# A change to a kernel

A Trainium2 kernel in Tile for eight cores. Each change is traced through the code before it is run; then its result is given, and at the end why.

## The inputs

From the reference program:

~~~python
kernel_name = 'mk_seq_preln_d1_jaxref_r8_a9350a'
~~~

The reference program's inputs, by name, type and shape, before any split over the cores:

~~~text
L0_attn_x: bfloat16 [1, 2048, 128]
L0_attn_Wq: bfloat16 [128, 1024]
L0_attn_bq: bfloat16 [1024]
L0_attn_Wk: bfloat16 [128, 1024]
L0_attn_bk: bfloat16 [1024]
L0_attn_Wv: bfloat16 [128, 1024]
L0_attn_bv: bfloat16 [1024]
L0_attn_Wo: bfloat16 [1024, 128]
L0_attn_bo: bfloat16 [128]
L0_ffn_gate_w: bfloat16 [128, 8]
L0_ffn_w1: bfloat16 [8, 128, 512]
L0_ffn_b1: bfloat16 [8, 512]
L0_ffn_w2: bfloat16 [8, 512, 128]
L0_ffn_b2: bfloat16 [8, 128]
~~~

## The kernel

This version passes the check below.

~~~python
import math
import ml_dtypes
import numpy as np
from concourse import mybir
import concourse.bass as bass
ACT = mybir.ActivationFunctionType
OP = mybir.AluOpType
BF = mybir.dt.bfloat16
F32 = mybir.dt.float32
U32 = mybir.dt.uint32
ENG = mybir.EngineType
GROUPS = [list(range(8))]
ALL = ("core_a", "core_b", "hbm")
def input_shard_spec():
    return {
        "L0_attn_x": (None, ALL, None),
        "L0_ffn_w1": (ALL, None, None),
        "L0_ffn_b1": (ALL, None),
    }
def _tables():
    a = np.arange(2048, dtype=np.float64) * (math.pi / 4096.0)
    cos, tan = np.cos(a), np.tan(a)
    col = np.zeros((8, 128, 6), np.float32)
    row = np.zeros((8, 128, 512), ml_dtypes.bfloat16)
    for r in range(8):
        for t in range(2):
            s = slice(r * 256 + t * 128, r * 256 + t * 128 + 128)
            col[r, :, t] = cos[s]
            col[r, :, 2 + t] = tan[s]
            col[r, :, 4 + t] = 1e-6 / cos[s]
            ratio = 1.0 + tan[s][:, None] * tan[s][None, :]
            row[r, :, 256 + 128 * t:384 + 128 * t] = np.triu(ratio).astype(ml_dtypes.bfloat16)
        row[r, :, 0:256] = tan[r * 256:r * 256 + 256].astype(ml_dtypes.bfloat16)[None, :]
    eye = np.eye(128, dtype=np.float32)
    fold = np.zeros((128, 256), np.float32)
    fold[:, 0:128] = eye - 1.0 / 128.0
    fold[0, 128:256] = 1.0 / 128.0
    return col, row, eye.astype(ml_dtypes.bfloat16), fold.astype(ml_dtypes.bfloat16), eye
def kernel(tc, ins, outs):
    nc = tc.nc
    out = outs[0]
    col_np, row_np, id_np, fold_np, eye_np = _tables()
    col_d = nc.inline_tensor(col_np, name="tab_col")
    row_d = nc.inline_tensor(row_np, name="tab_row")
    id_d = nc.inline_tensor(id_np, name="tab_id")
    fold_d = nc.inline_tensor(fold_np, name="tab_fold")
    eye_d = nc.inline_tensor(eye_np, name="tab_eye")
    order = {ENG.PE, ENG.Activation, ENG.DVE, ENG.Pool, ENG.SP}
    with tc.sbuf_pool(name="sb", bufs=1) as sb, tc.sbuf_pool(name="rot", bufs=4) as rot, \
            tc.psum_pool(name="ps", bufs=1) as psp, tc.manual_schedule(engines=order):
        A0, A1, B0, B1, C0, C1, W0, W1 = range(8)
        gen = [0]
        def bank(b, dtype=F32, shape=None):
            gen[0] += 1
            shape = shape or [128, 1024 if dtype == BF else 512]
            return psp.tile(shape, dtype, name=f"ps{gen[0]}", offset=2048 * b)
        def tl(shape, dtype, name):
            return sb.tile(shape, dtype, name=name)
        def mm(o, lhsT, rhs, start):
            return nc.tensor.matmul(o, lhsT=lhsT, rhs=rhs, start=start, stop=True, skip_group_check=True)
        rc = tl([128, 8, 130], BF, "rc")
        pr_sb = tl([128, 8, 130], BF, "pr_sb")
        w1a = tl([128, 8, 512], BF, "w1a")
        every = [tl([32, 8, 4, 128], BF, f"every{t}") for t in range(2)]
        bkv = tl([128, 512], BF, "bkv")
        nc.gpsimd.memset(bkv[:].bitcast(U32), 0)
        wz = tl([128, 512], BF, "wz")
        nc.vector.memset(wz[:].bitcast(U32), 0)
        mhalf = tl([128, 1], F32, "mhalf")
        nc.vector.memset(mhalf[:], -0.5)
        vcs = [tl([128, 16, 130], BF, f"vcs{t}") for t in range(2)]
        for t in range(2):
            nc.vector.memset(vcs[t][:, :, 64:65], 1.0)
        bp = tl([128, 768], BF, "bp")
        nc.gpsimd.memset(bp[:].bitcast(U32), 0)
        bqp, b1p, b2p = bp[:, 0:128], bp[:, 128:640], bp[:, 640:768]
        pf = tl([128, 8, 130], BF, "pf")
        nc.gpsimd.memset(pf[:, 0, :].bitcast(U32), 0)
        combT = [tl([128, 128], BF, f"combT{t}") for t in range(2)]
        for t in range(2):
            nc.gpsimd.memset(combT[t][:].bitcast(U32), 0)
        def load(eng, shape, dtype, name, src, dst=None):
            t = tl(shape, dtype, name) if dst is None else None
            eng.dma_start(out=t[:] if dst is None else dst, in_=src)
            return t
        x_sb = load(nc.sync, [128, 2, 128], BF, "x_sb", ins["L0_attn_x"][0].rearrange("(t p) d -> p t d", p=128))
        wk = load(nc.scalar, [128, 1024], BF, "wk", ins["L0_attn_Wk"][:, :])
        ident = load(nc.sync, [128, 128], BF, "ident", id_d[:, :])
        load(nc.sync, None, None, None, ins["L0_attn_bk"].ap().rearrange("(a b) -> a b", a=2), bkv[0:2, :])
        wv = load(nc.sync, [128, 1024], BF, "wv", ins["L0_attn_Wv"][:, :])
        pid = nc.scalar.partition_id()
        col = load(nc.scalar, [128, 6], F32, "col", col_d[bass.ds(pid, 1), :, :].squeeze(0))
        bvb = load(nc.sync, [128, 1024], BF, "bvb", ins["L0_attn_bv"][:].unsqueeze(0).broadcast_to((128, 1024)))
        wq = load(nc.sync, [128, 1024], BF, "wq", ins["L0_attn_Wq"][:, :])
        load(nc.sync, None, None, None, ins["L0_attn_bq"].ap().rearrange("(a b) -> a b", a=8), bqp[0:8, :])
        w1o = load(nc.sync, [128, 512], BF, "w1o", ins["L0_ffn_w1"][0])
        load(nc.sync, None, None, None, ins["L0_ffn_b1"][:, :], b1p[0:1, :])
        fold = load(nc.sync, [128, 256], BF, "fold", fold_d[:, :])
        bob = load(nc.sync, [128, 128], BF, "bob", ins["L0_attn_bo"][:].unsqueeze(0).broadcast_to((128, 128)))
        gwb = load(nc.sync, [128, 8], BF, "gwb", ins["L0_ffn_gate_w"][:, :])
        eye = load(nc.sync, [128, 128], F32, "eye", eye_d[:, :])
        load(nc.sync, None, None, None, ins["L0_ffn_b2"][:, :], b2p[0:8, :])
        wo = load(nc.sync, [128, 8, 128], BF, "wo", ins["L0_attn_Wo"].ap().rearrange("(c p) d -> p c d", c=8))
        w2 = tl([128, 8, 4, 128], BF, "w2")
        def load_w2(q):
            s = slice(4 * q, 4 * q + 4)
            nc.sync.dma_start(out=w2[:, s, :, :], in_=ins["L0_ffn_w2"][s].rearrange("e (p c) d -> p e c d", c=4))
        warm = tl([128, 1], F32, "warm")
        nc.scalar.activation(warm[:], mhalf[:], ACT.Gelu)
        row = load(nc.scalar, [128, 512], BF, "row", row_d[bass.ds(pid, 1), :, :].squeeze(0))
        def sel(r, n=128):
            return ident[:, r:r + 1].broadcast_to((128, n))
        dummy = bank(C1)
        for i in range(8):
            mm(dummy[:], wz[:, 0:128], wz[:], True)
        def keep_warm(b, n):
            d = bank(b)
            for i in range(n):
                mm(d[:, 0:256], wz[:, 0:128], wz[:, 0:256], True)
        cc_ctx = tc.collective(replica_groups=GROUPS, sems=5,
                               shared_outs=[rc[:], pr_sb[:], w1a[:], every[0][:], every[1][:]])
        with cc_ctx as cc:
            sem_rc, sem_pr, sem_w1, sem_o0, sem_o1 = cc.sems
            xn = tl([128, 2, 128], BF, "xn")
            xnT = tl([128, 256], BF, "xnT")
            stt = tl([128, 2, 2, 6], F32, "stt")
            mv = tl([128, 2, 2, 2], F32, "mv")
            rs = tl([128, 2, 2], F32, "rs")
            def ln_stats(src, k, t):
                nc.vector.bn_stats(out=stt[:, k, t, :], in_=src)
                nc.vector.bn_aggr(out=mv[:, k, t, :], in_=stt[:, k, t, :])
                nc.vector.tensor_scalar(out=rs[:, k, t:t + 1], in0=mv[:, k, t, 1:2], scalar1=1e-5, scalar2=None, op0=OP.add)
                nc.gpsimd.tensor_tensor(out=rs[:, k, t:t + 1], in0=rs[:, k, t:t + 1], in1=mhalf[:], op=OP.pow)
            def ln_apply(dst, src, k, t):
                nc.vector.tensor_scalar(out=dst, in0=src, scalar1=mv[:, k, t, 0:1], scalar2=rs[:, k, t:t + 1],
                                        op0=OP.subtract, op1=OP.mult)
            for t in range(2):
                ln_stats(x_sb[:, t, :], 0, t)
            kvp = {}
            kvb = {(0, 0, 0): A0, (0, 0, 1): A1, (0, 1, 0): B0, (0, 1, 1): B1,
                   (1, 0, 0): C0, (1, 0, 1): C1, (1, 1, 0): W0, (1, 1, 1): W1}
            def kv_bias(t, kv, h):
                kvp[t, kv, h] = bank(kvb[t, kv, h])
                if kv == 0:
                    mm(kvp[t, kv, h][:], sel(h), bkv[:], True)
            kp = [tl([128, 1024], BF, f"kp{t}") for t in range(2)]
            def vcopy(o, i):
                nc.vector.tensor_copy(out=o, in_=i)
            def kv_mm(t, kv, h):
                ps = kvp[t, kv, h]
                s = slice(512 * h, 512 * h + 512)
                mm(ps[:], xnT[:, 128 * t:128 * t + 128], (wk, wv)[kv][:, s], kv == 1)
                if kv == 0:
                    nc.scalar.activation(kp[t][:, s], ps[:], ACT.Relu, scale=col[:, t:t + 1])
                else:
                    nc.vector.tensor_tensor(out=vcs[t][:, 8 * h:8 * h + 8, 0:64], in0=ps[:].rearrange("p (h d) -> p h d", d=64),
                                            in1=bvb[:, s].rearrange("p (h d) -> p h d", d=64), op=OP.add)
            def v_tan(t, hs=slice(0, 16)):
                nc.vector.tensor_scalar(out=vcs[t][:, hs, 65:130], in0=vcs[t][:, hs, 0:65], scalar1=col[:, 2 + t:3 + t],
                                        scalar2=None, op0=OP.mult)
            def x_tr(t):
                xt = bank((W0, W1)[t], BF)
                nc.tensor.transpose(xt[:, 0:128], xn[:, t, :], ident[:])
                (nc.scalar.copy if t else vcopy)(xnT[:, 128 * t:128 * t + 128], xt[:, 0:128])
            ln_apply(xn[:, 0, :], x_sb[:, 0, :], 0, 0)
            x_tr(0)
            kv_bias(0, 0, 0)
            ln_apply(xn[:, 1, :], x_sb[:, 1, :], 0, 1)
            kv_bias(0, 1, 0)
            kv_mm(0, 1, 0)
            x_tr(1)
            kv_mm(0, 0, 0)
            for t, kv, h in ((0, 1, 1), (0, 0, 1), (1, 1, 0), (1, 0, 0), (1, 1, 1), (1, 0, 1)):
                kv_bias(t, kv, h)
                kv_mm(t, kv, h)
            for h, n in ((0, 8), (8, 4)):
                nc.gpsimd.tensor_tensor(out=vcs[0][:, h:h + n, 65:130], in0=vcs[0][:, h:h + n, 0:65],
                                        in1=col[:, 2:3].unsqueeze(2).broadcast_to((128, n, 65)), op=OP.mult)
            v_tan(1, slice(0, 8))
            v_tan(0, slice(12, 16))
            v_tan(1, slice(8, 16))
            qT = tl([128, 8, 256], BF, "qT")
            qt = tl([128, 8, 256], BF, "qt")
            kT = [tl([128, 8, 128], BF, f"kT{t}") for t in range(2)]
            def q_bias(g, ps):
                mm(ps[:], bqp, ident[:, 2 * g:2 * g + 2].unsqueeze(2).broadcast_to((128, 2, 256)), True)
            bqc = tl([128, 8], F32, "bqc")
            def bq_tr(ps):
                nc.tensor.transpose(ps[:, 0:128], bqp, ident[:])
                nc.scalar.copy(bqc[:], ps[:, 0:8])
            def q_mm(g, ps, first=False):
                for i in range(2):
                    pr = 2 * g + i
                    mm(ps[:, 256 * i:256 * i + 256], wq[:, 128 * pr:128 * pr + 128], xnT[:], first and i == 0)
            def q_act(g, ps):
                nc.scalar.activation(qT[:, 2 * g:2 * g + 2, :], ps[:].rearrange("p (a b) -> p a b", a=2), ACT.Relu)
            def q_pair(pr, ps, dve=False):
                i = ps[:, 256 * (pr % 2):256 * (pr % 2) + 256]
                if dve:
                    nc.vector.tensor_scalar(out=qT[:, pr, :], in0=i, scalar1=bqc[:, pr:pr + 1], scalar2=0.0,
                                            op0=OP.add, op1=OP.max)
                else:
                    nc.scalar.activation(qT[:, pr, :], i, ACT.Relu, bias=bqc[:, pr:pr + 1])
            def q_tan(eng, g):
                s = slice(2 * g, 2 * g + 2)
                eng.tensor_tensor(out=qt[:, s, :], in0=qT[:, s, :],
                                        in1=row[:, 0:256].unsqueeze(1).broadcast_to((128, 2, 256)), op=OP.mult)
            def qp_tan(pr):
                nc.gpsimd.tensor_tensor(out=qt[:, pr, :], in0=qT[:, pr, :], in1=row[:, 0:256], op=OP.mult)
            def k_tr(t, ps):
                for pr in range(8):
                    nc.tensor.transpose(ps[:, 128 * pr:128 * pr + 128], kp[t][:, 128 * pr:128 * pr + 128], ident[:])
            def k_half(h, copy):
                copy(kT[1][:, 4 * h:4 * h + 4, :], ktb[:, 512 * h:512 * h + 512].rearrange("p (a b) -> p a b", a=4))
            def k_copy(t, ps):
                nc.vector.tensor_copy(out=kT[t][:], in_=ps[:].rearrange("p (a b) -> p a b", a=8))
            st_all = tl([128, 8, 130], BF, "st_all")
            st_0 = tl([128, 8, 130], BF, "st_0")
            def st_mm(t, prs, ps, first):
                for i, pr in enumerate(prs):
                    for par in range(2):
                        h = 2 * pr + par
                        mm(ps[64 * par:64 * par + 64, i * 130:i * 130 + 130], kp[t][:, 64 * h:64 * h + 64],
                           vcs[t][:, h, :], first and i == 0)
            def st_copy(dst, prs, ps, copy):
                n = len(prs)
                copy(dst[:, prs[0]:prs[0] + n, :], ps[:, 0:130 * n].rearrange("p (a f) -> p a f", f=130))
            quarter = [range(2 * g, 2 * g + 2) for g in range(4)]
            third = [range(0, 3), range(3, 6), range(6, 8)]
            sbank = [bank(B0), bank(B1), bank(W0), bank(W1)]
            qb = [bank(A0)]
            for t, gs in ((0, (0, 1, 2)), (None, ()), (1, (0, 1)), (0, (3,)), (1, (2, 3))):
                for g in gs:
                    st_mm(t, quarter[g], sbank[g], t == 0)
                if t == 1:
                    for g in gs:
                        st_copy(st_all, quarter[g], sbank[g], nc.scalar.copy if g % 2 else vcopy)
                if t is None:
                    bq_tr(bank(A1, BF))
                    q_mm(0, qb[0], True)
                    q_pair(0, qb[0])
                    qp_tan(0)
            q_pair(1, qb[0])
            inc_rc = cc.remote_dma_broadcast_einops(rc[:], st_all[:], remote_sem=sem_rc, rearrange="R p S f -> S p R f")
            cc.wait_inc(sem_rc, inc_rc, acquire=[rc[:]])
            qp_tan(1)
            nc.vector.memset(w2[0:1, 0:4, 0, 0:1], 0.0)
            load_w2(0)
            qb += [bank(A1), bank(C1), bank(A0)]
            q_mm(1, qb[1], True)
            for pr in (2, 3):
                q_pair(pr, qb[1], True)
            q_tan(nc.gpsimd, 1)
            ktb = bank(C0, BF)
            k_tr(0, ktb)
            k_copy(0, ktb)
            q_bias(2, qb[2])
            q_mm(2, qb[2])
            q_act(2, qb[2])
            q_tan(nc.gpsimd, 2)
            q_bias(3, qb[3])
            q_mm(3, qb[3])
            q_act(3, qb[3])
            q_tan(nc.gpsimd, 3)
            w1f = tl([128, 512], BF, "w1f")
            o_t = {}
            def o_banks(t, h):
                o_t[t, h] = bank(((A0, C0), (B0, C0))[t][h], F32, [128, 2, 512])
            row_mask = [row[:, 256 + 128 * t:384 + 128 * t] for t in range(2)]
            sms = {}
            def sc_mm(t, quad, ps):
                for i in range(4):
                    pr = 4 * quad + i
                    for par in range(2):
                        r = slice(64 * par, 64 * par + 64)
                        mm(ps[par][:, 128 * i:128 * i + 128], kT[t][r, pr, :], qT[r, pr, 128 * t:128 * t + 128], True)
            raws = {}
            def sc_raw(t, quad, ps, pars=(0, 1)):
                for par in pars:
                    raw = raws[t, quad, par] = rot.tile([128, 4, 128], BF, name="sraw")
                    nc.scalar.copy(raw[:], ps[par][:].rearrange("p (a b) -> p a b", a=4))
            def sc_half(t, quad, par, b):
                ps = bank(b)
                r = slice(64 * par, 64 * par + 64)
                for i in range(4):
                    pr = 4 * quad + i
                    mm(ps[:, 128 * i:128 * i + 128], kT[t][r, pr, :], qT[r, pr, 128 * t:128 * t + 128], True)
                return ps
            def sc_mul(t, quad, pool=(), pars=(0, 1)):
                for par in pars:
                    sm = sms[t, quad, par] = rot.tile([128, 4, 128], BF, name="smask")
                    (nc.gpsimd if par in pool else nc.vector).tensor_tensor(
                        out=sm[:], in0=raws[t, quad, par][:], in1=row_mask[t].unsqueeze(1).broadcast_to((128, 4, 128)),
                        op=OP.mult)
            def sc_direct(t, quad, par, ps, half):
                if half == 0:
                    sms[t, quad, par] = rot.tile([128, 4, 128], BF, name="smask")
                nc.vector.tensor_tensor(out=sms[t, quad, par][:, 2 * half:2 * half + 2, :],
                                        in0=ps[:, 256 * half:256 * half + 256].rearrange("p (a b) -> p a b", a=2),
                                        in1=row_mask[t].unsqueeze(1).broadcast_to((128, 2, 128)), op=OP.mult)
            def sc_mask(t, quad, ps, pool=(), pars=(0, 1)):
                for par in pars:
                    sc_raw(t, quad, ps, (par,))
                    sc_mul(t, quad, pool, (par,))
            started = set()
            def o_mm(t, pr, par, lhsT, rhs):
                k = t, pr // 4, par
                mm(o_t[t, pr // 4][:, par, 65 * (pr % 4):65 * (pr % 4) + 65], lhsT, rhs, k not in started)
                started.add(k)
            def intra(t, prs):
                for pr in prs:
                    quad, i = divmod(pr, 4)
                    for par in range(2):
                        o_mm(t, pr, par, sms[t, quad, par][:, i, :], vcs[t][:, 2 * pr + par, 0:65])
            def inter(t, st, prs):
                ts = slice(128 * t, 128 * t + 128)
                for pr in prs:
                    for qq, f in ((qT, 0), (qt, 65)):
                        for par in range(2):
                            r = slice(64 * par, 64 * par + 64)
                            o_mm(t, pr, par, qq[r, pr, ts], st[r, pr, f:f + 65])
            sc0 = [bank(W0), bank(W1)]
            sc_mm(0, 0, sc0)
            sc_raw(0, 0, sc0)
            fb = bank(C1)
            mm(fb[:], fold[:, 0:128], w1o[:], True)
            mm(fb[:], fold[:, 128:256], b1p, False)
            sc1 = [bank(B0), bank(B1)]
            sc_mm(0, 1, sc1)
            nc.vector.tensor_tensor(out=rc[:, 1:6:2, :], in0=rc[:, 0:5:2, :], in1=rc[:, 1:6:2, :], op=OP.add)
            nc.vector.tensor_tensor(out=pf[:, 3:5, :], in0=rc[:, 1:2, :].broadcast_to((128, 2, 130)), in1=rc[:, 2:4, :], op=OP.add)
            nc.vector.tensor_tensor(out=rc[:, 6, :], in0=rc[:, 5, :], in1=rc[:, 6, :], op=OP.add)
            nc.vector.tensor_copy(out=pf[:, 1:3, :], in_=rc[:, 0:2, :])
            nc.vector.tensor_tensor(out=pf[:, 5:8, :], in0=pf[:, 4:5, :].broadcast_to((128, 3, 130)), in1=rc[:, 4:7, :], op=OP.add)
            nc.vector.memset(w2[0:1, 4:8, 0, 0:1], 0.0)
            load_w2(1)
            inc_pr = cc.remote_dma_broadcast_einops(pr_sb[:], pf[:], remote_sem=sem_pr, rearrange="R p S f -> S p R f")
            cc.wait_inc(sem_pr, inc_pr, acquire=[pr_sb[:]])
            sc_raw(0, 1, sc1)
            ktb = bank(W0, BF)
            k_tr(1, ktb)
            sc_mul(0, 0)
            k_half(0, vcopy)
            sc_mul(0, 1)
            nc.scalar.copy(w1f[:], fb[:])
            inc_w1 = cc.remote_dma_broadcast_einops(w1a[:], w1f[:], remote_sem=sem_w1, repeat="R p f -> S p R f")
            cc.wait_inc(sem_w1, inc_w1, acquire=[w1a[:]])
            o_banks(0, 0)
            o_banks(0, 1)
            stb = [bank(W1), bank(B0), bank(B1)]
            for g in range(2):
                st_mm(0, third[g], stb[g], True)
                st_copy(st_0, third[g], stb[g], nc.scalar.copy)
            intra(0, range(4))
            inter(0, pr_sb, range(8))
            intra(0, range(4, 8))
            k_half(1, nc.scalar.copy)
            st_mm(0, third[2], stb[2], True)
            st_copy(st_0, third[2], stb[2], nc.scalar.copy)
            sc10 = [sc_half(1, 0, 0, W0), sc_half(1, 0, 1, W1)]
            gw = tl([128, 8], F32, "gw")
            nc.gpsimd.tensor_copy(out=gw[:], in_=gwb[:])
            o_sb = [tl([128, 16, 64], BF, f"o_sb{t}") for t in range(2)]
            den = [tl([128, 16], F32, f"den{t}") for t in range(2)]
            def n_max(t, h):
                nc.vector.tensor_scalar(out=den[t][:].rearrange("p (b a) -> p b a", b=2)[:, :, 4 * h:4 * h + 4],
                                        in0=o_t[t, h][:, :, 0:260].rearrange("p b (a f) -> p b a f", f=65)[:, :, :, 64],
                                        scalar1=col[:, 4 + t:5 + t], scalar2=None, op0=OP.max)
            def n_rec(t, h):
                d = den[t][:].rearrange("p (b a) -> p b a", b=2)[:, :, 4 * h:4 * h + 4]
                nc.vector.reciprocal(d, d)
            def n_part(t, h, a0=0, a1=4):
                nc.vector.tensor_tensor(out=o_sb[t][:, 8 * h + 2 * a0:8 * h + 2 * a1, :].rearrange("p (a b) d -> p b a d", b=2),
                                        in0=o_t[t, h][:, :, 0:260].rearrange("p b (a f) -> p b a f", f=65)[:, :, a0:a1, 0:64],
                                        in1=den[t][:].rearrange("p (b a) -> p b a", b=2)[:, :, 4 * h + a0:4 * h + a1]
                                        .unsqueeze(3).broadcast_to((128, 2, a1 - a0, 64)), op=OP.mult)
            oT = [tl([128, 8, 128], BF, f"oT{t}") for t in range(2)]
            pb = {}
            def tr_o(t, hf):
                of = o_sb[t][:].rearrange("p h d -> p (h d)")
                pb[t, hf] = bank(((A0, C0), (B0, C0))[t][hf], BF)
                for i in range(4):
                    c = 4 * hf + i
                    nc.tensor.transpose(pb[t, hf][:, 128 * i:128 * i + 128], of[:, 128 * c:128 * c + 128], ident[:])
            def cp_o(t, hf):
                (vcopy if hf else nc.scalar.copy)(oT[t][:, 4 * hf:4 * hf + 4, :],
                                                  pb[t, hf][:, 0:512].rearrange("p (a b) -> p a b", a=4))
            def tr_q(t, q, b):
                of = o_sb[t][:].rearrange("p h d -> p (h d)")
                pb[t, q] = bank(b, BF)
                for i in range(2):
                    c = 2 * q + i
                    nc.tensor.transpose(pb[t, q][:, 128 * i:128 * i + 128], of[:, 128 * c:128 * c + 128], ident[:])
            def cp_q(t, q, copy):
                copy(oT[t][:, 2 * q:2 * q + 2, :], pb[t, q][:, 0:256].rearrange("p (a b) -> p a b", a=2))
            yp = {}
            def resid(t):
                yp[t] = bank((W0, C1)[t])
                mm(yp[t][:, 0:128], ident[:], x_sb[:, t, :], True)
                mm(yp[t][:, 0:128], ident[:], bob[:], False)
            def wo_mm(t, c0, c1):
                for c in range(c0, c1):
                    mm(yp[t][:, 0:128], oT[t][:, c, :], wo[:, c, :], False)
            yc = tl([128, 2, 128], F32, "yc")
            xn2 = tl([128, 2, 128], BF, "xn2")
            ycT = tl([128, 256], F32, "ycT")
            xnT2 = tl([128, 256], BF, "xnT2")
            top = tl([128, 2, 8], F32, "top")
            df = tl([128, 2, 4], F32, "df")
            comb = tl([128, 2, 8], F32, "comb")
            m12 = tl([128, 2, 2, 8], F32, "m12")
            lg = {}
            def ln2_a(t):
                ln_stats(yp[t][:, 0:128], 1, t)
            def ln2_c(t):
                nc.vector.tensor_scalar(out=yc[:, t, :], in0=yp[t][:, 0:128], scalar1=mv[:, 1, t, 0:1], scalar2=None,
                                        op0=OP.subtract)
            def ln2_b(t):
                nc.vector.tensor_scalar(out=xn2[:, t, :], in0=yc[:, t, :], scalar1=rs[:, 1, t:t + 1], scalar2=None,
                                        op0=OP.mult)
            def ln2_t(t):
                tp = bank((A0, B0)[t], BF)
                nc.tensor.transpose(tp[:, 0:128], xn2[:, t, :], ident[:])
                nc.scalar.activation(xnT2[:, 128 * t:128 * t + 128], tp[:, 0:128], ACT.Copy, bias=1.0)
            def yc_t(t):
                tp = bank((A1, C0)[t])
                nc.tensor.transpose(tp[:, 0:128], yc[:, t, :], eye[:])
                nc.scalar.copy(ycT[:, 128 * t:128 * t + 128], tp[:, 0:128])
            def gate_mm(t):
                lg[t] = bank(C0)[:, 0:8] if t else yp[0][:, 128:136]
                mm(lg[t], ycT[:, 128 * t:128 * t + 128], gw[:], t == 1)
            def gate_x(t):
                nc.vector.max(out=top[:, t, :], in_=lg[t])
            def gate_d(t):
                nc.vector.tensor_scalar(out=df[:, t, 0:1], in0=top[:, t, 0:1], scalar1=top[:, t, 1:2], scalar2=rs[:, 1, t:t + 1],
                                        op0=OP.subtract, op1=OP.mult)
            def gate_t(t):
                nc.scalar.activation(df[:, t, 1:2], df[:, t, 0:1], ACT.Tanh, scale=0.5)
            def gate_b(t):
                nc.vector.tensor_scalar(out=df[:, t, 2:3], in0=df[:, t, 1:2], scalar1=-0.5, scalar2=0.5, op0=OP.mult, op1=OP.add)
                nc.vector.tensor_scalar(out=m12[:, t, 0, :], in0=lg[t], scalar1=top[:, t, 0:1], scalar2=df[:, t, 1:2],
                                        op0=OP.is_equal, op1=OP.mult)
                nc.vector.tensor_scalar(out=m12[:, t, 1, :], in0=lg[t], scalar1=top[:, t, 1:2], scalar2=df[:, t, 2:3],
                                        op0=OP.is_ge, op1=OP.mult)
            def gate_c(t):
                nc.vector.tensor_tensor(out=comb[:, t, :], in0=m12[:, t, 0, :], in1=m12[:, t, 1, :], op=OP.add)
            def b2_tr(t):
                ps = bank((B0, C0)[t])
                nc.tensor.transpose(ps[0:8, 0:128], comb[:, t, :], eye[:])
                nc.vector.tensor_copy(out=combT[t][0:8, :], in_=ps[0:8, 0:128])
            def b2_mm(t):
                mm(yp[t][:, 0:128], combT[t][:], b2p, False)
            def x2_add(t):
                nacc = rot.tile([128, 128], F32, name="acc")[:]
                nc.vector.tensor_tensor(out=nacc, in0=yp[t][:, 0:128], in1=acc[t], op=OP.add)
                acc[t] = nacc
            hsl = {}
            hpl = {}
            acc = {}
            mine = [tl([128, 128], BF, f"mine{t}") for t in range(2)]
            ypl = {}
            def e_h(t, e, gelu=True):
                ps = hpl[t, e] = bank((A0, W1)[e % 2] if 8 * t + e < 4 else (A0, B0, W1)[(8 * t + e - 4) % 3])
                for c in range(4):
                    mm(ps[:, 128 * c:128 * c + 128], w1a[:, e, c::4], xnT2[:, 128 * t:128 * t + 128], True)
                if gelu:
                    e_g(t, e)
            def e_g(t, e):
                hs = rot.tile([128, 4, 128], BF, name="hs")
                nc.scalar.activation(hs[:], hpl[t, e][:].rearrange("p (a b) -> p a b", a=4), ACT.Gelu)
                hsl[t, e] = hs
            def e_y(t, e):
                ps = ypl[t, e] = bank((B1, A1)[e % 2] if 8 * t + e < 6 else (W0, B1, A1)[(8 * t + e) % 3])
                for c in range(4):
                    mm(ps[:, 0:128], hsl[t, e][:, c, :], w2[:, e, c, :], c == 0)
            def e_acc(t, e):
                nacc = mine[t][:] if e == 7 else rot.tile([128, 128], F32, name="acc")[:]
                if t in acc:
                    nc.vector.scalar_tensor_tensor(out=nacc, in0=ypl[t, e][:, 0:128], scalar=comb[:, t, e:e + 1],
                                                   in1=acc[t], op0=OP.mult, op1=OP.add)
                else:
                    nc.vector.tensor_scalar(out=nacc, in0=ypl[t, e][:, 0:128], scalar1=comb[:, t, e:e + 1], scalar2=None,
                                            op0=OP.mult)
                acc[t] = nacc
            def e_last(t, e):
                hb = [bank(b) for b in (W1, C0)]
                for i in range(2):
                    for c in range(2):
                        mm(hb[i][:, 128 * c:128 * c + 128], w1a[:, e, 2 * i + c::4], xnT2[:, 128 * t:128 * t + 128], True)
                hs = [rot.tile([128, 2, 128], BF, name="hs2") for i in range(2)]
                for i in range(2):
                    nc.scalar.activation(hs[i][:], hb[i][:, 0:256].rearrange("p (a b) -> p a b", a=2), ACT.Gelu)
                def y():
                    ps = ypl[t, e] = bank(B0)
                    for c in range(4):
                        mm(ps[:, 0:128], hs[c // 2][:, c % 2, :], w2[:, e, c, :], c == 0)
                return y
            n_max(0, 0)
            n_rec(0, 0)
            n_part(0, 0, 0, 2)
            n_max(0, 1)
            n_part(0, 0, 2, 4)
            n_rec(0, 1)
            n_part(0, 1, 0, 2)
            n_part(0, 1, 2, 4)
            sc_direct(1, 0, 1, sc10[1], 0)
            sc_raw(1, 0, sc10, (0,))
            sc_mul(1, 0, (0,), (0,))
            tr_o(0, 0)
            cp_o(0, 0)
            o_banks(1, 0)
            inter(1, st_0, range(2))
            tr_q(0, 2, A1)
            cp_q(0, 2, nc.scalar.copy)
            resid(0)
            tr_q(0, 3, C0)
            cp_q(0, 3, vcopy)
            wo_mm(0, 0, 6)
            wo_mm(0, 6, 8)
            sc_direct(1, 0, 1, sc10[1], 1)
            sc11 = [sc_half(1, 1, 0, A0), sc_half(1, 1, 1, A1)]
            sc_raw(1, 1, sc11, (1,))
            sc_raw(1, 1, sc11, (0,))
            ln2_a(0)
            ln2_c(0)
            sc_mul(1, 1, (), (1,))
            inter(1, pr_sb, range(4))
            inter(1, st_0, range(2, 4))
            o_banks(1, 1)
            inter(1, st_0, range(4, 8))
            inter(1, pr_sb, range(4, 8))
            yc_t(0)
            intra(1, range(4))
            ln2_b(0)
            ln2_t(0)
            sc_mul(1, 1, (), (0,))
            gate_mm(0)
            intra(1, range(4, 8))
            n_max(1, 0)
            gate_x(0)
            n_rec(1, 0)
            gate_d(0)
            gate_t(0)
            n_part(1, 0)
            e_h(0, 0)
            e_h(0, 1)
            n_max(1, 1)
            gate_b(0)
            n_rec(1, 1)
            gate_c(0)
            tr_o(1, 0)
            cp_o(1, 0)
            n_part(1, 1)
            e_y(0, 0)
            e_h(0, 2)
            e_acc(0, 0)
            e_y(0, 1)
            e_h(0, 3)
            e_acc(0, 1)
            tr_o(1, 1)
            cp_o(1, 1)
            e_y(0, 2)
            e_acc(0, 2)
            resid(1)
            wo_mm(1, 0, 4)
            e_h(0, 4)
            e_y(0, 3)
            e_acc(0, 3)
            wo_mm(1, 4, 8)
            ln2_a(1)
            ln2_c(1)
            b2_tr(0)
            e_h(0, 5)
            yc_t(1)
            ln2_b(1)
            b2_mm(0)
            x2_add(0)
            e_h(0, 6)
            e_y(0, 4)
            gate_mm(1)
            gate_x(1)
            e_acc(0, 4)
            ln2_t(1)
            gate_d(1)
            e_h(0, 7)
            gate_t(1)
            e_y(0, 5)
            e_acc(0, 5)
            gate_b(1)
            e_h(1, 0)
            e_y(0, 6)
            gate_c(1)
            e_acc(0, 6)
            e_h(1, 1)
            e_y(0, 7)
            e_acc(0, 7)
            e_h(1, 2)
            def send(t, sem):
                inc = cc.remote_dma_broadcast_einops(every[t][:], mine[t][:], remote_sem=sem,
                                                     repeat="R (p b) d -> S p R b d", sizes={"b": 4})
                cc.wait_inc(sem, inc, acquire=[every[t][:]])
                nc.sync.dma_start(out=out[0].rearrange("(r t p b) d -> t p r (b d)", r=8, t=2, b=4)[t],
                                  in_=every[t][:].rearrange("p r b d -> p r (b d)"))
            send(0, sem_o0)
            for e in range(7):
                e_y(1, e)
                e_acc(1, e)
                if e == 0:
                    b2_tr(1)
                if e < 4:
                    e_h(1, e + 3)
                elif e == 4:
                    last = e_last(1, 7)
                if e == 1:
                    b2_mm(1)
                    x2_add(1)
            last()
            e_acc(1, 7)
            send(1, sem_o1)
~~~

## The check

Each version is built for the chip and then run in the instruction-level simulator with its race detector on. The run must end, and the outputs must be finite and agree with the reference within bounds. A version can fail by a data race, a semaphore race, a deadlock, NaN or inf, wrong values, a read of memory that it has not written, or a refusal by the build. The simulator fills memory that was never written with NaN and refuses most reads of bytes that still belong to an earlier tile. Tile gives a tile its slot at its first write; tiles of one tag take their slots in the order in which the code first writes them, while other ready work may be reordered; a deadlock over slots is found when the kernel is built.

## Change 1, to the kernel above

~~~diff
--- before.py
+++ after.py
@@ -445,7 +445,7 @@
             def gate_c(t):
                 nc.vector.tensor_tensor(out=comb[:, t, :], in0=m12[:, t, 0, :], in1=m12[:, t, 1, :], op=OP.add)
             def b2_tr(t):
-                ps = bank((B0, C0)[t])
+                ps = bank(C0)
                 nc.tensor.transpose(ps[0:8, 0:128], comb[:, t, :], eye[:])
                 nc.vector.tensor_copy(out=combT[t][0:8, :], in_=ps[0:8, 0:128])
             def b2_mm(t):
@@ -540,9 +540,9 @@
             gate_x(0)
             n_rec(1, 0)
             gate_d(0)
-            gate_t(0)
             n_part(1, 0)
             e_h(0, 0)
+            gate_t(0)
             e_h(0, 1)
             n_max(1, 1)
             gate_b(0)
@@ -569,30 +569,30 @@
             wo_mm(1, 4, 8)
             ln2_a(1)
             ln2_c(1)
-            b2_tr(0)
             e_h(0, 5)
+            e_y(0, 4)
+            e_acc(0, 4)
             yc_t(1)
             ln2_b(1)
-            b2_mm(0)
-            x2_add(0)
             e_h(0, 6)
-            e_y(0, 4)
             gate_mm(1)
             gate_x(1)
-            e_acc(0, 4)
+            e_y(0, 5)
+            e_acc(0, 5)
             ln2_t(1)
             gate_d(1)
             e_h(0, 7)
             gate_t(1)
-            e_y(0, 5)
-            e_acc(0, 5)
+            e_y(0, 6)
+            e_acc(0, 6)
             gate_b(1)
             e_h(1, 0)
-            e_y(0, 6)
+            b2_tr(0)
             gate_c(1)
-            e_acc(0, 6)
+            e_y(0, 7)
+            b2_mm(0)
+            x2_add(0)
             e_h(1, 1)
-            e_y(0, 7)
             e_acc(0, 7)
             e_h(1, 2)
             def send(t, sem):
~~~

### Trace

1. Hunks in order.
   - `b2_tr`: for t=0 the bank goes from B0 to C0; t=1 stays on C0.
   - `gate_t(0)` moves behind `e_h(0, 0)` (Activation queue, `df[:,0,1:2]`).
   - In the tail, `b2_tr(0)`, `b2_mm(0)` and `x2_add(0)` move much later. `e_y(0,4)`, `e_y(0,5)` and `e_y(0,6)` with their `e_acc` move earlier. `e_y(0,7)` now stands before `b2_mm(0)`. The moves touch PSUM banks B1, A1, W0 and C0, the tags "hs" and "acc", `combT[0]` and `yp[0]`.

2. `gate_t(0)`. It reads `df[:,0,0:1]`, written by `gate_d(0)`, which is still earlier. Its result is read by `gate_b(0)`, which stands after `n_max(1, 1)` and so is still later. `e_h(0, 0)` puts only a Gelu in front of it on ScalarE. This costs at most a table switch. It closes.

3. C0 for `b2_tr(0)`. Who holds C0 at that point? `cp_o(1,1)` has read the transposes. `yc_t(1)` then takes C0 and copies it to `ycT`. `gate_mm(1)` next takes `bank(C0)[:, 0:8]` as `lg[1]`. Its readers are `gate_x(1)` and the two `lg[t]` lines of `gate_b(1)`. In the new order `gate_b(1)`, `e_h(1, 0)`, `b2_tr(0)`, all of those come before the new tile. `gate_c(1)` reads only `m12`. The next user, `b2_tr(1)`, comes after the `combT[0]` copy. C0 closes.

4. B0 users. `e_h(0,5)` gives (5-4)%3=1, B0; `e_h(1,0)` gives (8-4)%3=1, B0. The B0 tile of `b2_tr(0)` is gone, and nothing else relied on it. `combT[0]` rows 0:8 are written in `b2_tr(0)` before `b2_mm(0)` reads them, and the remaining rows were zeroed by memset.

5. Banks of the expert outputs in the new order, by `e_y`:
   - (0,4): 4<6, `(B1, A1)[0]` = B1
   - (0,5): A1
   - (0,6): not <6, `(W0, B1, A1)[6 % 3]` = W0
   - (0,7): 7%3=1, B1
   - (1,0): 8%3=2, A1

   B1's earlier tile, from `e_y(0,2)`, is read by `e_acc(0,2)` before `e_y(0,4)`. A1's, from `e_y(0,3)`, is read by `e_acc(0,3)` before `e_y(0,5)`. Both are fine.

6. W0 at `e_y(0,6)`: is its earlier tile finished? `resid(0)` sets `yp[t] = bank((W0, C1)[t])`, so `yp[0]` sits in W0. Its accessors after the two matmuls of `resid(0)` are the `wo_mm(0,...)` matmuls, `ln2_a(0)`, `ln2_c(0)`, `gate_mm(0)` with `lg[0] = yp[0][:, 128:136]`, `gate_x(0)`, `gate_b(0)`, then `b2_mm(0)` with `mm(yp[t][:, 0:128], combT[t][:], b2p, False)`, and last `x2_add(0)`, which reads `yp[t][:, 0:128]`.

   Before the change, `x2_add(0)` stood ahead of `e_h(0, 6)`, and `e_y(0, 6)` came long after it, so W0 was free. Now the order is `gate_t(1)`, `e_y(0, 6)`, `e_acc(0, 6)`, `gate_b(1)`, `e_h(1, 0)`, `b2_tr(0)`, `gate_c(1)`, `e_y(0, 7)`, `b2_mm(0)`, `x2_add(0)`. The new W0 tile is first written while two accesses of `yp[0]` are still to come.

7. What follows? A tile's release depends on all its accessors, so the release of `yp[0]` waits for `x2_add(0)` on VectorE. The first matmul of `e_y(0,6)` needs the 2048-byte range at offset 2048*6, so it waits for that release. `x2_add(0)` needs `b2_mm(0)`, a TensorE instruction behind `e_y(0,6)`.

   Can `b2_mm(0)` overtake? `tc.manual_schedule(engines=order)` lists PE, so the written order holds, and the Trainium skill's tensor engine page says matmuls stay in program order. VectorE is stuck too: `e_acc(0,6)` reads the blocked result and stands ahead of `x2_add(0)`. The cycle is `e_y(0,6)` → release of `yp[0]` → `x2_add(0)` → `b2_mm(0)` → `e_y(0,6)`.

8. If the offset were handed over regardless, `c == 0` in `e_y(0,6)` would overwrite columns 0:128 of W0. `b2_mm(0)` would then touch bytes now belonging to another tile, giving a stale access or wrong sums. No reading leaves this place correct.

9. Remaining places. In the "acc" chain, `e_acc(0,6)` makes a rot tile, `x2_add(0)` reads it and makes another, and `e_acc(0,7)` writes `mine[0]`; four slots suffice. In "hs", `e_y(0,4)` now runs before `e_h(0,6)`, so fewer tiles are live. `comb[:,0,:]` is written by `gate_c(0)` far earlier. The sum is only reordered, which is harmless within tolerance.

10. Weighing. The one fault is W0, held by `yp[0]` across `e_y(0,6)`. It is certain on every schedule and turns up as a slot cycle, most likely when the kernel is built. A refused access to the old tile's bytes is the second possibility. The forecast is a deadlock.

Verdict before the run: it deadlocks (chance of passing: 3 in 100).

### Result

The version deadlocked.

~~~text
concourse.bass_interp.DeadlockException: Deadlock detected!
Tile ps65_789 (needed by I-790, InstMatmult from kernel.py::60) is waiting for a slot of tag 'offset=12288 bytes=2048 bufs=1 align_bytes=32' of pool 'ps' (bufs=1); all of that tag's slots are held by ps38_518.
If the tiles on a line above must be live at the same time, raise bufs= for their tag or give some of them another tag.
If tiles on the same bytes must be live at the same time, give one of them other bytes, for example with offset= or a larger ring window.
Core 0, ins I-791, InstMatmult from kernel.py::60 deadlocked waiting for instruction I-790, InstMatmult from kernel.py::60 to start in instruction I-791
Core 0, ins I-792, InstMatmult from kernel.py::60 deadlocked waiting for instruction I-791, InstMatmult from kernel.py::60 to start in instruction I-792
Core 0, ins I-795, InstTensorScalarPtr from kernel.py::479 deadlocked waiting for instruction I-793, InstMatmult from kernel.py::60 to complete in instruction I-795
Core 0, ins I-796, InstTensorScalarPtr from kernel.py::440 deadlocked waiting for instruction I-795, InstTensorScalarPtr from kernel.py::479 to start in instruction I-796
Core 0, ins I-797, InstTensorScalarPtr from kernel.py::441 deadlocked waiting for instruction I-796, InstTensorScalarPtr from kernel.py::440 to start in instruction I-797
Core 0, ins I-798, InstTensorScalarPtr from kernel.py::443 deadlocked waiting for instruction I-796, InstTensorScalarPtr from kernel.py::440 to complete in instruction I-798
Core 0, ins I-798, InstTensorScalarPtr from kernel.py::443 deadlocked waiting for instruction I-797, InstTensorScalarPtr from kernel.py::441 to start in instruction I-798
Core 0, ins I-801, InstMatmult from kernel.py::60 deadlocked waiting for instruction I
~~~

## Trying a fix

Steps 6 and 7 found it: offset 12288 is 2048*6, W0; ps65_789 is the tile of `e_y(0, 6)`, ps38_518 is `yp[0]`. Expert 6 needs another bank until `x2_add(0)` has run. Raising the bound to 8 keeps the new order.

~~~diff
--- before.py
+++ after.py
@@ -471,5 +471,5 @@
                 hsl[t, e] = hs
             def e_y(t, e):
-                ps = ypl[t, e] = bank((B1, A1)[e % 2] if 8 * t + e < 6 else (W0, B1, A1)[(8 * t + e) % 3])
+                ps = ypl[t, e] = bank((B1, A1)[e % 2] if 8 * t + e < 8 else (W0, B1, A1)[(8 * t + e) % 3])
                 for c in range(4):
                     mm(ps[:, 0:128], hsl[t, e][:, c, :], w2[:, e, c, :], c == 0)
~~~

`e_y(0, 6)` takes B1 after `e_acc(0, 4)`, and `e_y(0, 7)` takes A1 after `e_acc(0, 5)`. `e_y(1, 0)` also takes A1, with `e_acc(0, 7)` in front of it. W0 is next taken by `e_y(1, 1)`, behind `x2_add(0)`. At most three "hs" tiles are live, within four slots. The risk is a hidden fault around C0 or the moved `gate_t(0)`; both read clean, so a pass is likely. Chance of passing: 93 in 100.

The patched version passed the check.

The pass confirms that moving expert 6 off W0 removes the cycle; the patched version was not run on a chip. The patch cures the fault and keeps every moved line. It gives up an overlap: `e_y(0, 7)` and `e_y(1, 0)` now share A1, so the second waits for `e_acc(0, 7)`. Placing `e_y(0, 6)` and `e_acc(0, 6)` behind `x2_add(0)` would also break the cycle by the reading; that was not run. No run tested the moved `gate_t(0)` alone.

## Why change 1 failed

The deciding rule is that a slot is held until its tile is released, and the release waits for every accessor; the message states the first half. The written order, which `manual_schedule` keeps, closes the cycle. Before the change `x2_add(0)` preceded `e_h(0, 6)`, so W0 was free in time. A deadlock over slots is found when the kernel is built, so nothing reaches a chip.

The trace in hindsight. Step 6 decided the case, by listing the accessors of `yp[0]` and finding two of them after `e_y(0,6)`; step 7 closed the cycle. Both hold. The run settles the doubt left in step 10 between a slot cycle and a refused access: the cycle came first. Step 8's overwrite was not run. The patched version passes with C0 used as in step 3 and with `gate_t(0)` moved as in step 2. Step 2 is wrong to say that the move costs at most a table switch: the Gelu of `e_h(0, 0)` waits for matmuls that read `w1a`, and `gate_t(0)` behind it on ScalarE now waits for them too. That closes no cycle, and no cost was measured.

To carry over. When work on a PSUM tile is moved later, or the first write of another tile at its offset is moved earlier, list the tiles that share those bytes. The new tile's first write waits for every use of the old tile, reads and writes alike. Where a use is written behind that first write, check whether it needs anything that stands behind the write in an engine's kept order or that reads its result; if it does, the wait closes a cycle.
